# A change to a kernel

A Trainium2 kernel in Tile. Each change is traced through the code before it is run; then its result is given, and at the end why.

## The inputs

From the reference program:

~~~python
kernel_name = 'mk_conv_preact_d4_conv_nchw8_2fc29a'
~~~

The reference program's inputs, by name, type and shape:

~~~text
x: float32 [8192, 8, 16, 16]
L0_conv_core0: float32 [1, 8, 8, 8]
L0_conv_core1: float32 [8, 16, 16, 8]
L0_conv_core2: float32 [8, 16, 16, 1]
L0_conv_bias: float32 [8, 16, 16]
L1_conv_lin_w: float32 [8, 8, 9]
L1_conv_lin_b: float32 [8, 8]
L1_conv_gamma: float32 [8]
L1_conv_beta: float32 [8]
L2_conv_weight: float32 [8, 8, 3, 3]
L2_conv_bias: float32 [8]
L3_conv_weight: float32 [8, 8, 3, 3]
L3_conv_bias: float32 [8]
~~~

## The kernel

This version passes the check below. Parts that the changes do not touch are left out, as marked.

~~~python
from contextlib import ExitStack
import concourse.bass as bass
import concourse.tile as tile
from concourse import bass_isa, mybir
from concourse._compat import with_exitstack
from concourse.masks import make_identity
F32 = mybir.dt.float32
F32R = mybir.dt.float32r
BF16 = mybir.dt.bfloat16
INT8 = mybir.dt.int8
AF = mybir.ActivationFunctionType
ALU = mybir.AluOpType
AX = mybir.AxisListType
PSUM = bass.MemoryType.PSUM
DRAM = bass.MemoryType.DRAM
P = 128
C, H, W = 8, 16, 16
CH = C * H
F = P * W
G = 4
R = 8
NQ = 4
QS = P // NQ
BANK = QS * W
EPS = 1e-5
MAGIC = 12582912.0
KEEP = 15
class InOrder:
    def __init__(self, tc, engine):
        self.tc, self.engine = tc, engine
    def __getattr__(self, name):
        op = getattr(self.engine, name)
        def call(*args, **kwargs):
            return self.tc.keep_in_program_order(op(*args, **kwargs))
        return call
PERIOD = 10.656
PHASE = {"v": 0, "bias": 1.54, "q": 7.7, "c2h1": 12.14, "stz1": 13.11, "z1": 13.14, "c2h0": 13.31, "add1": 16.49,
         "stz": 16.6, "sq": 22.55, "sums": 23.87, "small": 26.9, "sqm": 29.82, "var": 30.26, "pow": 30.35,
         "rows": 31.97, "spread": 34.19, "t": 37.31, "hi": 41.83, "lo": 42.91, "c": 43.38, "edl": 46.57,
         "corr": 47.92, "c3h0a": 49.14, "c3h0b": 49.16, "c3h1a": 52.31, "c3h1b": 52.51, "out0": 53.28, "out1": 53.29}
LEAD = 4
TURN = 6.0
PHASE2 = {"relu": 0.0, "add": 0.3, "sums": 12.6, "rows": 18.9, "spr": 19.2, "sq": 7.5, "red": 13.8, "cp": 14.1, "cen": 20.4,
          "store": 20.7, "sig": 15.0, "pow": 15.3, "rng": 21.6, "top": 21.9, "addv": 0.31}
SHIFT2 = {-5: {"top": 9.4, "relu": -3, "sq": -1.3},
# ... lines 46 to 50 left out
SPLIT = {0: 0.5, 1: 0.5, 2: 0.5, 3: 0.5, -2: 0.25, -1: 0.75, -3: 0.25}
POOL2 = {-4: 0.5, -3: 0.5, -2: 0.5, -1: 0.5, -5: 0.25}
SHARE = 24
PACK0 = [("c0", R * C), ("c1", R * H), ("core2", 2 * R * W), ("bias0", W)]
PACK1 = [("w1", 9 * C), ("core2r", 2 * R * W), ("linb", C), ("gamma", 1), ("beta", 1), ("w2", 9 * C), ("bias2", 1), ("w3", 9 * C), ("bias3", 1)]
PACK2 = [("w2all", C * C * 9), ("w3all", C * C * 9), ("bias2all", C)]
@with_exitstack
def tile_net(ctx: ExitStack, tc: tile.TileContext, xb, xt_in, pack0, pack1, pack2, out):
    nc = tc.nc
    NT = xt_in.shape[0]
    pe, dve, act, pool = (InOrder(tc, e) for e in (nc.tensor, nc.vector, nc.scalar, nc.gpsimd))
    const = ctx.enter_context(tc.tile_pool(name="const", bufs=1))
    dram = ctx.enter_context(tc.tile_pool(name="dram", bufs=1, space=DRAM))
    x1_d = [dram.tile([P, F], F32, name=f"x1_d{t}", tag=f"x1_d{t}") for t in range(NT)]
    y_d = [dram.tile([P, F], F32, name=f"y_d{t}", tag=f"y_d{t}") for t in range(NT)]
    limb_d = [dram.tile([2, QS, 4 * BANK], F32, name=f"limb_d{k}", tag=f"limb_d{k}") for k in range(4)]
    x2_d = [dram.tile([P, F], F32, name=f"x2_d{t}", tag=f"x2_d{t}") for t in range(NT)]
    def load_pack(src, parts, t):
        nc.scalar.dma_start(t, src)
        views, at = {}, 0
        for key, n in parts:
            views[key] = t[:, at:at + n]
            at += n
        return views
    hold = ctx.enter_context(tc.tile_pool(name="hold", bufs=1))
    xs, bs, ys, sqs, (xh,), ex = ([hold.tile([P, F], F32, name=f"{n}{k}") for k in range(m)]
                            for n, m in (("xs", 4), ("bs", 2), ("ys", 2), ("sq", 2), ("xh", 1), ("ex", 2)))
    us = [hold.tile([P, 2 * F], F32, name=f"u{k}") for k in range(2)]
    STAY = 4
# ... lines 80 to 85 left out
    LATE = 6 if NT >= KEEP + STAY + 3 else 0
# ... lines 87 to 89 left out
    def load2(i, what="yx"):
        for k in what:
            if k == "x":
                T2[i]["x"] = x_slots[i % KEEP]
            else:
                T2[i]["y"] = y_stay[i] if i < STAY else y_slots[(i - STAY + 1) % len(y_slots)]
            if i >= STAY:
                nc.sync.dma_start(T2[i][k], (x1_d if k == "x" else y_d)[order2[i]])
    first = ExitStack()
    const1 = first.enter_context(tc.tile_pool(name="const1", bufs=1))
    w0 = load_pack(pack0, PACK0, const1.tile(list(pack0.shape), F32, name="w0"))
    ident = const.tile([P, P], F32, name="ident")
    make_identity(nc, ident)
    mhalf = const.tile([P, G], F32, name="mhalf")
    pool.memset(mhalf, -0.5)
    def blocks(n, value, name):
        t = const.tile([P, P // n], F32, name=name)
        dve.tensor_reduce(t, ident.rearrange("p (j k) -> p j k", k=n), AX.X, ALU.add)
        dve.tensor_scalar(t, t, value, None, ALU.mult)
        return t
    def square_blocks(n, value, name):
        one = blocks(n, value, f"{name}_b")
        t = const.tile([P, P], F32, name=name)
        dve.tensor_copy(t.rearrange("p (j k) -> p j k", k=n), one.unsqueeze(2).to_broadcast([P, P // n, n]))
        return t
    shz = const.tile([P, H + 2], F32, name="shz")
    she = const.tile([P, H + 2], F32, name="she")
# ... lines 117 to 120 left out
    core01 = const1.tile([P, R, CH], F32, name="core01")
    L = {}
    def late_constants(late):
        scratch, rest = ys[1][:, 0:6 * CH], ys[1][:, 6 * CH:]
        w = load_pack(pack1, PACK1, late.tile(list(pack1.shape), F32, name="w1"))
        w.update(load_pack(pack2, PACK2, rest[:, 0:pack2.shape[1]]))
        yield "load"
        def band(wr, sh, dtype, name):
            acc, tmp = (scratch[:, k * 3 * CH:(k + 1) * 3 * CH].rearrange("p (k h) -> p k h", h=H) for k in range(2))
            b = (const1 if name == "1" else const).tile([P, 3, CH], dtype, name=f"band_{name}", tag=f"band_{name}")
            bv = b.rearrange("p k (c h) -> p (k c) h", c=C)
            wr = wr.rearrange("p (k n) -> p k n", k=3)
            for kh in range(3):
                wv = wr[:, kh, :].unsqueeze(2).to_broadcast([P, 3 * C, H])
                mv = sh[:, kh:kh + H].unsqueeze(1).to_broadcast([P, 3 * C, H])
                if kh == 0:
                    dve.tensor_tensor(acc, wv, mv, ALU.mult)
                    continue
                dve.tensor_tensor(tmp, wv, mv, ALU.mult)
                dve.tensor_tensor(bv if kh == 2 else acc, acc, tmp, ALU.add)
            L[f"band{name}"] = b
        odd = const1.tile([P, 2], F32, name="odd")
        dve.tensor_reduce(odd[:, 0:1], ident[:, 1:P:2], AX.X, ALU.add)
        dve.tensor_scalar(odd[:, 1:2], odd[:, 0:1], -2.0, 1.0, ALU.mult, ALU.add)
        high = scratch[:, 0:2 * R * W].bitcast(F32R)
        core2r = L["core2r"] = const1.tile([P, 2 * R * W], F32R, name="core2r")
        dve.tensor_copy(high, w["core2r"])
        dve.tensor_scalar(w["core2r"], w["core2r"], odd[:, 0:1], None, ALU.mult)
        dve.scalar_tensor_tensor(core2r, high.bitcast(F32), odd[:, 1:2], w["core2r"], ALU.mult, ALU.add)
        yield "limbs"
        for k in ("gamma", "beta", "bias2", "bias3"):
            L[k] = const.tile([P, 1], F32, name=k)
            dve.tensor_copy(L[k], w[k])
        L["grp"] = grp = blocks(32, 1.0 / 512, "grp")
        pair = w["bias2all"].rearrange("p (g k) -> p g k", k=C // G)
        dve.tensor_tensor(pair, pair, grp.unsqueeze(2).to_broadcast([P, G, C // G]), ALU.mult)
        mb = const.tile([P, 1], F32, name="mb")
        dve.tensor_reduce(mb, w["bias2all"], AX.X, ALU.add)
        dve.tensor_scalar(mb, mb, 512.0 * G / C, None, ALU.mult)
        dve.tensor_tensor(L["bias2"], L["bias2"], mb, ALU.subtract)
        dve.tensor_tensor(L["bias3"], L["bias3"], mb, ALU.add)
        b1 = L["b1"] = const.tile([P, 1], F32, name="b1")
        dve.tensor_reduce(b1, w["linb"], AX.X, ALU.add)
        band(w["w1"], shz, F32, "1")
        g0, g1, g2 = (L["band1"][:, k] for k in range(3))
        fast = L["fast1"] = const1.tile([P, 6, CH], F32, name="fast1")
# ... lines 167 to 176 left out
        w2max = const.tile([P, 1], F32, name="w2max")
        dve.tensor_reduce(w2max, w["w2all"], AX.X, ALU.max, apply_absolute_value=True)
        sw = L["sw"] = const.tile([P, 1], F32, name="sw")
        dve.reciprocal(sw, w2max)
# ... lines 181 to 192 left out
        mean3 = L["mean3"] = const.tile([P, C], F32, name="mean3")
        dve.tensor_reduce(mean3, w["w3all"].rearrange("p (o n) -> p o n", o=C), AX.X, ALU.add,
                          apply_absolute_value=True)
        dve.tensor_scalar(mean3, mean3, 1.0 / (C * 9), None, ALU.mult)
        own = blocks(16, 1.0, "own")
        dve.tensor_tensor(own, own, mean3, ALU.mult)
        scale3 = L["scale3"] = const.tile([P, 1], F32, name="scale3")
        dve.tensor_reduce(scale3, own, AX.X, ALU.add)
        pos3 = late.tile([P, 9 * C], F32, name="pos3")
# ... lines 202 to 206 left out
        sign3 = L["sign3"] = const.tile([P, 3, CH], F32R, name="sign3")
        dve.tensor_copy(sign3, L["band3"])
        yield "band 3"
        wsum = L["wsum"] = const.tile([P, 2, 32], F32, name="wsum")
# ... lines 211 to 213 left out
        mod32 = const.tile([P, 32], F32, name="mod32")
        dve.tensor_reduce(mod32, ident.rearrange("p (q j) -> p j q", j=32), AX.X, ALU.add)
        quarter = L["quarter"] = blocks(32, 1.0, "quarter")
        gpad = L["gpad"] = const.tile([P, NQ, 32], F32, name="gpad")
        dve.memset(gpad, 0.0)
        gcols = range(0, 16, 16)
        for k in gcols:
            dve.tensor_copy(gpad[:, :, k:k + G], quarter.unsqueeze(1).to_broadcast([P, NQ, G]))
        def select(name, ks, t=None):
            t = L[name] = const.tile([P, CH], F32, name=name) if t is None else t
            tv = t.rearrange("p (g n) -> p g n", g=G)
            a, b = ([mod32[:, G * k:G * k + G].unsqueeze(2).to_broadcast([P, G, CH // G]) for k in ks] + [None])[:2]
            if b is None:
                dve.tensor_copy(tv, a)
            else:
                dve.tensor_tensor(tv, a, b, ALU.add)
        select("sel1", [1])
        L["select"] = select
        select("corr", [2])
        yield "statistics"
    def diagonal(n):
        ts = []
        for k in range(2):
            t = const.tile([P, NQ, 32], F32, name=f"diag_{n}_{k}")
            nc.gpsimd.memset(t, 0.0)
            ts.append(t)
        return ts
    bnst = const.tile([P, NT, 2], F32, name="bnst")
    bnw = const.tile([P, 6], F32, name="bnw")
    gnst = const.tile([P, NT, 2 * G], F32, name="gnst")
    amax = const.tile([P, NT // 4 + 1], F32, name="amax")
    HALVES = [(0, P // 2), (P // 2, P)]
    def samples(t):
        return t.rearrange("p (b w) -> p b w", w=W)
    def over_w(stat, a, b):
        return stat[:, a:b].unsqueeze(2).to_broadcast([P, b - a, W])
    def reduce_w(dst, src, op=ALU.add):
        for a, b in HALVES:
            dve.tensor_reduce(dst[:, a:b], samples(src)[:, a:b], AX.X, op)
    def group_stats(mv, sums, rows, name):
        n = sums.shape[2]
        turned = small.tile([P, 2 * n], F32, name=f"turned_{name}", tag="turned")
        dve.transpose(turned, sums.rearrange("p a n -> p (a n)"))
        dve.tensor_reduce(mv.rearrange("p a m -> p (a m)"), turned.rearrange("p (m k) -> p m k", k=rows), AX.X, ALU.add)
        dve.tensor_scalar(mv, mv, 1.0 / 512, None, ALU.mult)
        sq = small.tile([P, mv.shape[2]], F32, name=f"sq_{name}", tag="sqm")
        dve.tensor_tensor(sq, mv[:, 0], mv[:, 0], ALU.mult)
        dve.scalar_tensor_tensor(mv[:, 1], mv[:, 1], EPS, sq, ALU.add, ALU.subtract)
        pool.tensor_tensor(mv[:, 1], mv[:, 1], mhalf[:, :mv.shape[2]], ALU.pow)
    def group_spread(dst, mv, rows):
        dve.transpose(dst.rearrange("p a n -> p (a n)"),
                      mv.rearrange("p a m -> p (a m)").unsqueeze(2).to_broadcast([P, 2 * mv.shape[2], rows]))
    with first as s:
        small = s.enter_context(tc.tile_pool(name="small1", bufs=3))
        wk = s.enter_context(tc.tile_pool(name="wk", bufs=2))
        ps_u = s.enter_context(tc.tile_pool(name="ps_u", bufs=1, space=PSUM))
        ps_m = s.enter_context(tc.tile_pool(name="ps_m", bufs=3, space=PSUM))
        ps_s = s.enter_context(tc.tile_pool(name="ps_s", bufs=1, space=PSUM))
        T = [dict() for _ in range(NT)]
        stat = ps_s.tile([P, BANK], F32, name="stat", tag="stat")
        spread0 = stat[:, 0:128].rearrange("p (a n) -> p a n", a=2)
        spread1 = stat[:, 128:384].rearrange("p (a n) -> p a n", a=2)
        spreads = [stat[:, a:a + 2 * QS].rearrange("p (a n) -> p a n", a=2) for a in (384, 448)]
        x1n = [const1.tile([P, P, W + 2], F32, name=f"x1n_{k}") for k in range(2)]
        for t in x1n:
            pool.memset(t[:, :, 0:W + 2:W + 1], 0.0)
        xls = [const1.tile([P, F], F32R, name=f"xl{k}") for k in range(2)]
        def load_b(t):
            T[t]["xb"] = bs[t % 2]
            n = F // 2 if t == 0 else F
            for a in range(0, F, n):
                nc.sync.dma_start(T[t]["xb"][:, a:a + n], xb[t][:, a:a + n])
        def load_t(t):
            T[t]["x"] = xs[t % 4]
            nc.sync.dma_start(T[t]["x"], xt_in[t])
        def add_bias(t):
            v = samples(T[t]["x"])
            pool.tensor_tensor(v, v, bias0_t.unsqueeze(1).to_broadcast([P, P, W]), ALU.add)
        NB = 64
        def rows_b(t):
            return t.rearrange("p (n k) -> p n k", k=32)
        def norm_b_square(t):
            T[t]["sqb"] = sqs[1 if t == 1 else 0]
            n = F // 2 if t == 0 else F
            for a in range(0, F, n):
                act.activation(T[t]["sqb"][:, a:a + n], T[t]["xb"][:, a:a + n], AF.Square)
        def norm_b_sums(t):
            sums = small.tile([P, 2, NB], F32, name=f"sumb_{t}", tag="sumb")
            for k, src in ((0, T[t]["xb"]), (1, T[t].pop("sqb"))):
                for a in range(0, NB, NB // 2):
                    dve.tensor_reduce(sums[:, k, a:a + NB // 2], rows_b(src)[:, a:a + NB // 2], AX.X, ALU.add)
            T[t]["sumb"] = sums
        def norm_b_stats(t):
            T[t]["mvb"] = small.tile([P, 2, 4], F32, name=f"mvb_{t}", tag="mvb")
            group_stats(T[t]["mvb"], T[t].pop("sumb"), W, f"b{t}")
        def norm_b_spread(t):
            group_spread(spread0, T[t].pop("mvb"), W)
        def norm_b_apply(t, q=None):
            xb = T[t]["xb"]
            if q in (None, 0):
                T[t]["xn"] = xb if t else ys[0]
            xn = T[t]["xn"]
            n = NB // 2 if q is None else NB // NQ
            for k, op, i in ((0, ALU.subtract, xb), (1, ALU.mult, xn)):
                for a in range(0, NB, n) if q is None else [q * n]:
                    cols = slice(a, a + n)
                    dve.tensor_tensor(rows_b(xn)[:, cols], rows_b(i)[:, cols],
                                      spread0[:, k, cols].unsqueeze(2).to_broadcast([P, n, 32]), op)
        def limbs(t, q):
            cols = slice(q * BANK, (q + 1) * BANK)
            x, d = T[t]["xn"][:, cols], limb_d[(t * NQ + q) % len(limb_d)]
            hi = xh[:, cols].bitcast(F32R)
            act.copy(hi, x)
            pool.tensor_tensor(x.bitcast(F32R), x, hi.bitcast(F32), ALU.subtract)
            for k, half in enumerate((hi.bitcast(F32), x)):
                for i in range(4):
                    nc.sync.dma_start(d[k][:, i * BANK:(i + 1) * BANK], half[32 * i:32 * i + 32])
        def fetch(t, q):
            m = t * NQ + q
            T[t]["xl", q] = xls[m % 2]
            d = limb_d[m % len(limb_d)].rearrange("k r n -> (k r) n")
            pool.dma_start(xls[m % 2], d.unsqueeze(1).to_broadcast([2 * QS, 2, 4 * BANK]))
        def expand(t, q, k):
            if k == 0:
                T[t]["u", q] = us[q % 2].rearrange("p (b n) -> p b n", b=QS)
            pu = ps_u.tile([P, 4, 2, 2 * R * W], F32, name=f"pu_{t}_{q}_{k}", tag="pu")
            if t == 0:
                xv = T[t]["xn"].rearrange("p (n m) -> p n m", m=CH)
                for j in range(2):
                    for i in range(4):
                        rows = slice(32 * i, 32 * i + 32)
                        pe.matmul(pu[:, i, j], xv[rows, (2 * q + k) * 2 + j],
                                  core2[rows].rearrange("p a n -> p (a n)"), start=True, stop=True)
            else:
                xv = T[t]["xl", q].rearrange("p (i n m) -> p i n m", i=4, m=CH)
                for i in range(4):
                    for j in range(2):
                        pe.matmul(pu[:, i, j], xv[:, i, 2 * k + j], L["core2r"], start=True, stop=True)
            act.copy(T[t]["u", q][:, 16 * k:16 * k + 16].rearrange("p b n -> p (b n)"),
                           pu.rearrange("p i j n -> p (i j n)"))
        def main(t, q, between, n0=None):
            u = T[t].pop(("u", q)).rearrange("p b (s n) -> p b s n", s=R)
            po = ps_m.tile([P, BANK], F32, name=f"po_{t}_{q}", tag="mm")
            parts = [(0, QS)] if n0 is None else [(0, n0), (n0, QS)]
            for a, b in parts:
                for r in range(R):
                    for f, args in between.get(r, ()) if b == QS else ():
                        f(*args)
                    pe.matmul(samples(po)[:, a:b], core01[:, r], u[:, a:b, r, :], start=(r == 0), stop=(r == R - 1))
            cols = slice(q * BANK, (q + 1) * BANK)
            x = T[t]["x"]
            dve.tensor_tensor(x[:, cols], po, x[:, cols], ALU.add)
        def norm_sums(t):
            T[t]["s"] = small.tile([P, 2, P], F32, name=f"s_{t}", tag="sums")
            act.activation(sqs[1], T[t]["x"], AF.Square)
            reduce_w(T[t]["s"][:, 0], T[t]["x"])
        def norm_stats(t):
            reduce_w(T[t]["s"][:, 1], sqs[1])
            T[t]["mv"] = small.tile([P, 2, G], F32, name=f"mv_{t}", tag="mv")
            group_stats(T[t]["mv"], T[t].pop("s"), 32, f"a{t}")
        def norm_apply(t):
            group_spread(spread1, T[t].pop("mv"), 32)
            x, xn = samples(T[t]["x"]), x1n[t % 2][:, :, 1:W + 1]
            for a, b in HALVES:
                for k, op, i in ((0, ALU.subtract, x), (1, ALU.mult, xn)):
                    dve.tensor_tensor(xn[:, a:b], i[:, a:b], over_w(spread1[:, k], a, b), op)
        def quarter_stats(t, q):
            cols, x = slice(q * BANK, (q + 1) * BANK), T[t]["x"]
            sums = small.tile([P, 2, QS], F32, name=f"sq_{t}_{q}", tag="sums")
            act.activation(xh[:, cols], x[:, cols], AF.Square)
            for k, src in enumerate((x, xh)):
                dve.tensor_reduce(sums[:, k], samples(src)[:, q * QS:(q + 1) * QS], AX.X, ALU.add)
            T[t]["mv", q] = small.tile([P, 2, 1], F32, name=f"mvq_{t}_{q}", tag="mv")
            group_stats(T[t]["mv", q], sums, 32, f"a{t}_{q}")
        def quarter_apply(t, q):
            spread = spreads[q % 2]
            group_spread(spread, T[t].pop(("mv", q)), 32)
            b = slice(q * QS, (q + 1) * QS)
            x, xn = samples(T[t]["x"])[:, b], x1n[t % 2][:, b, 1:W + 1]
            for k, op, i in ((0, ALU.subtract, x), (1, ALU.mult, xn)):
                dve.tensor_tensor(xn, i, over_w(spread[:, k], 0, QS), op)
        def conv1_scaled(t, q):
            x = x1n[t % 2][:, q * QS:(q + 1) * QS]
            x4, x2 = (wk.tile([P, QS, n], F32, name=f"{k}_{t}_{q}", tag=k, bufs=1) for k, n in (("x4", W), ("x2", W // 2)))
            act.activation(x4, x[:, :, 0:W], AF.Copy, scale=4.0)
            act.activation(x2, x[:, :, 1:W:2], AF.Copy, scale=2.0)
            T[t]["x4", q] = x4, x2
        def conv1_input(t, q):
            x = x1n[t % 2][:, q * QS:(q + 1) * QS]
            x4, x2 = T[t].pop(("x4", q))
            e, r = (wk.tile([P, n, QS, W // 4], F32, name=f"{k}_{t}_{q}", tag=k, bufs=1) for k, n in (("e", 4), ("r", 2)))
            v = wk.tile([P, 6, QS, W // 4], F32, name=f"v_{t}_{q}", tag="v")
# ... lines 406 to 415 left out
        NC = BANK // 4
        def conv1(t, q):
            v = T[t].pop(("v", q))
            pm, po = (ps_m.tile([P, k, NC], F32, name=f"{n}_{t}_{q}", tag="mm") for n, k in (("pm", 4), ("pc", 2)))
            for ps, at in ((pm, 0), (po, 4)):
                for k in range(ps.shape[1]):
                    pe.matmul(ps[:, k], L["fast1"][:, at + k], v[:, at + k], start=True, stop=True)
            m = wk.tile([P, 2, NC], F32, name=f"m_{t}_{q}", tag="m")
            act.activation(m[:, 0], pm[:, 0], AF.Identity, bias=L["b1"], scale=1.0)
            act.copy(m[:, 1], pm[:, 2])
            T[t]["m", q] = m, pm, po
        def conv1_direct(t, q):
            x = x1n[t % 2][:, q * QS:(q + 1) * QS]
            po = ps_m.tile([P, BANK], F32, name=f"pd_{t}_{q}", tag="mm")
            for k in range(3):
                pe.matmul(samples(po), L["band1"][:, k], x[:, :, k:k + W], start=(k == 0), stop=(k == 2))
            act.activation(T[t]["y"][:, q * BANK:(q + 1) * BANK], po, AF.Identity, bias=L["b1"], scale=1.0)
        def conv1_start(t):
            T[t]["y"] = y_of.get(t, ys[t % 2])
            T[t]["bst"] = small.tile([P, NQ, 6], F32, name=f"bst_{t}", tag="bst")
        def conv1_stats(t, q):
            dve.bn_stats(T[t]["bst"][:, q], T[t]["y"][:, q * BANK:(q + 1) * BANK])
            if q == NQ - 1:
                if t not in y_of:
                    nc.sync.dma_start(y_d[t], T[t]["y"])
                dve.bn_aggr(bnst[:, t], T[t]["bst"].rearrange("p q s -> p (q s)"))
                T[t].clear()
        def conv1_output(t, q):
# ... lines 444 to 446 left out
            sd = wk.tile([P, 2, NC], F32, name=f"sd_{t}_{q}", tag="sd", bufs=1)
# ... lines 448 to 451 left out
            ends = wk.tile([P, 2, NC], F32, name=f"ends_{t}_{q}", tag="ends", bufs=1)
# ... lines 453 to 459 left out
        def quarter_of(n, lag):
            t, q = divmod(n - lag, NQ)
            return (t, q) if 0 <= t < NT else None
        load_b(0)
        for t in range(min(3, NT)):
# ... lines 465 to 467 left out
        rest = late_constants(s.enter_context(tc.tile_pool(name="late", bufs=1)))
# ... lines 469 to 471 left out
        c0x = xs[3][:, 0:C * C * H].rearrange("p (n m h) -> p n m h", n=C, m=C)
        pool.tensor_tensor(c0x, w0["c0"].rearrange("p (n m) -> p n m", n=C).unsqueeze(3).to_broadcast([P, C, C, H]),
                           shz[:, 1:H + 1].unsqueeze(1).unsqueeze(1).to_broadcast([P, C, C, H]), ALU.mult)
        norm_b_stats(0)
        cps = ps_u.tile([P, 2 * C, H * R], F32, name="cps", tag="pu")
        for n in range(C):
            pe.matmul(cps[:, n], c0x[:, n].rearrange("p m h -> p (m h)"), w0["c1"], start=True, stop=True)
        c01v = core01.rearrange("p s (n h) -> p n h s", n=C)
        for n in range(0, C, C // 2):
# ... lines 481 to 493 left out
        LAG = NQ + 2
        for n in range(NT * NQ):
            t, q = divmod(n, NQ)
            steps = {}
            def at(r, ok, f, *args):
                if ok:
                    steps.setdefault(r, []).append((f, args))
            def at1(r, f, lag):
                if quarter_of(n, lag):
                    at(r, True, f, *quarter_of(n, lag))
            last, before, ahead = t == NT - 1, t > 0, t + 2 < NT
            if n > 0:
# ... lines 506 to 514 left out
            if n == 0 and NT > 1:
                at(1, True, norm_b_spread, 1)
                at(1, True, norm_b_apply, 1)
                at(1, True, add_bias, 1)
            if q == 0:
                if before and t - 1 not in y_of:
# ... lines 521 to 569 left out
        mps = ps_m.tile([P, BANK], F32, name="mps", tag="mm")
        pe.matmul(mps[:, 0:1], L["avg16"], shift, start=True, stop=True)
        for i in ((t - 1, 2), (t - 1, 3), (t, 0), (t, 1), (t, 2)):
            conv1_stats(*i)
        dve.tensor_scalar(shift, mps[:, 0:1], 1.0 * NT / seen, None, ALU.mult)
        dev = small.tile([P, 2, t], F32, name="dev", tag="turned")
# ... lines 576 to 582 left out
    bn_a = const.tile([P, 1], F32, name="bn_a")
    bn_b = const.tile([P, 1], F32, name="bn_b")
    with tc.tile_pool(name="bn", bufs=1) as bn, tc.tile_pool(name="bnp", bufs=1, space=PSUM) as bnp:
        moments = bnp.tile([P, 2], F32, name="moments")
        for k, src in enumerate((part, last)):
            nc.tensor.matmul(moments, L["avg16"], src, start=(k == 0), stop=(k == 1))
        bvar = bn.tile([P, 2], F32, name="bvar")
        nc.vector.tensor_scalar(bvar[:, 1:2], moments[:, 0:1], moments[:, 0:1], None, ALU.mult)
        nc.vector.scalar_tensor_tensor(bvar[:, 0:1], moments[:, 1:2], EPS, bvar[:, 1:2], ALU.add, ALU.subtract)
        nc.gpsimd.tensor_tensor(bvar[:, 0:1], bvar[:, 0:1], mhalf[:, 0:1], ALU.pow)
        nc.vector.tensor_scalar(nmean, moments[:, 0:1], shift, -1.0, ALU.add, ALU.mult)
        nc.vector.tensor_tensor(bn_a, L["gamma"], bvar[:, 0:1], ALU.mult)
        nc.vector.scalar_tensor_tensor(bn_b, nmean, bn_a, L["beta"], ALU.mult, ALU.add)
    def sums_pe(ps, x, sq):
        for k, src in ((0, x), (1, sq)):
            for w in range(0, W, 4):
                for q in range(NQ):
                    pe.matmul(ps[32 * q:32 * q + 32], L["wsum"][:, k], samples(src)[:, q * QS:(q + 1) * QS, w:w + 4],
                              start=(k == w == 0), stop=(k == 1 and w == W - 4))
    def put_quarter(ps):
        nc.vector.tensor_copy(ps[:, 0:NQ], L["quarter"])
    def stats_pow(mv):
        pool.tensor_tensor(mv[:, G:2 * G], mv[:, G:2 * G], mhalf[:, :G], ALU.pow)
    more = ctx.enter_context(tc.tile_pool(name="more", bufs=1))
    small = ctx.enter_context(tc.tile_pool(name="small", bufs=4))
    kept = {}
    with tc.tile_pool(name="p2", bufs=2) as p2, tc.tile_pool(name="ps2", bufs=2, space=PSUM) as ps2:
        T = T2
        x_slots[STAY + 6:STAY + 6] = [more.tile([P, F], F32, name=f"xk{k}") for k in range(2)]
        y_slots += [p2.tile([P, F], F32, name=f"yk{k}", bufs=1) for k in range(4)]
        psc = ps2.tile([P, 96], F32, name="psc2", tag="psc2", bufs=1)
        kps = ps2.tile([P, BANK], F32, name="kps", tag="gr")[:, 0:CH]
        for k in range(3):
            nc.tensor.matmul(kps, L["gpad"].rearrange("p q j -> p (q j)"), L["band3"][:, k],
                             start=(k == 0), stop=(k == 2))
        ksum = p2.tile([P, 4, P], F32, name="ksum", tag="top")[:, 0]
        nc.vector.tensor_tensor(ksum.rearrange("p (c h) -> p c h", c=C), kps.rearrange("p (c h) -> p c h", c=C),
                                L["mean3"].unsqueeze(2).to_broadcast([P, C, H]), ALU.mult)
        nc.vector.tensor_tensor(L["corr"], L["corr"], ksum, ALU.subtract)
        def operands3():
            part = const.tile([P, 3, G], F32, name="part")
            total = L["total"] = const.tile([P, 3, 32], BF16, name="total")
            dve.memset(total, 0.0)
            dve.tensor_reduce(part.rearrange("p k g -> p (k g)"), L["band2"].rearrange("p k (g n) -> p (k g) n", g=G), AX.X, ALU.add)
            for k in range(0, 3, 2):
                dve.tensor_tensor(part[:, 1], part[:, 1], part[:, k], ALU.add)
                dve.tensor_scalar(part[:, k], part[:, k], -1.0, None, ALU.mult)
            dve.tensor_copy(total[:, :, 0:G], part)
            dve.tensor_tensor(total[:, :, 2 * G:3 * G], part, total[:, :, 0:G], ALU.subtract)
            L["select"]("back2", [3], L["band3"][:, 0])
        def relu2(i):
            y = T[i]["y"]
            act.activation(y, y, AF.Relu, bias=bn_b, scale=bn_a)
        def share(table, i):
            return table.get(i if i < NT // 2 else i - NT, 0)
        def add2(i):
            n = int(F * share(SPLIT, i))
            if n < F:
                pool.tensor_tensor(T[i]["x"][:, n:], T[i]["x"][:, n:], T[i]["y"][:, n:], ALU.add)
        def addv2(i):
            n = int(F * share(SPLIT, i))
            if n:
                dve.tensor_tensor(T[i]["x"][:, :n], T[i]["x"][:, :n], T[i]["y"][:, :n], ALU.add)
        def square2(i):
            T[i]["sq"] = p2.tile([P, F], F32, name=f"sq2_{i}", tag="sq2")
            act.activation(T[i]["sq"], T[i]["x"], AF.Square)
        def sums2(i):
            T[i]["ps"] = ps2.tile([P, P], F32, name=f"gs_{i}", tag="gs")
            sums_pe(T[i]["ps"].rearrange("p (b w) -> p b w", w=4), T[i]["x"], T[i].pop("sq"))
        def stats2(i):
            st = psc[:, 32 + 32 * (i % 2):64 + 32 * (i % 2)]
            red = small.tile([P, 32], F32, name=f"s_c{i}", tag="s")
            dve.tensor_reduce(red, T[i].pop("ps").rearrange("p (b w) -> p b w", w=4), AX.X, ALU.add)
            dve.transpose(st, red)
        def means2(i):
            st, mv = psc[:, 32 + 32 * (i % 2):64 + 32 * (i % 2)], gnst[:, place[order2[i]]]
            T[i]["sq"] = small.tile([P, G], F32, name=f"sq_c{i}", tag="sqm")
            act.copy(mv[:, 0:G], st[:, 0:G])
            act.activation(T[i]["sq"], st[:, 0:G], AF.Square)
        def sigma2(i):
            st, mv = psc[:, 32 + 32 * (i % 2):64 + 32 * (i % 2)], gnst[:, place[order2[i]]]
            dve.scalar_tensor_tensor(mv[:, G:2 * G], st[:, G:2 * G], EPS, T[i].pop("sq"), ALU.add, ALU.subtract)
        def power2(i):
            stats_pow(gnst[:, place[order2[i]]])
        def wide2(i):
            T[i]["wide"] = p2.tile([P, 2 * G, P // G], F32, name=f"wide_{i}", tag="wide")
            act.copy(T[i]["wide"], gnst[:, place[order2[i]]].unsqueeze(2).to_broadcast([P, 2 * G, P // G]))
        def spread2(i):
            wide = T[i].pop("wide")
            T[i]["gb"] = ps = ps2.tile([P, BANK], F32, name=f"gb_{i}", tag="gb")
            if i % 4 == 0:
                T[i]["gr"] = ps2.tile([P, 4, P], F32, name=f"gr_{i}", tag="gr")
                T[i]["top"] = p2.tile([P, 4, P], F32, name=f"top_{i}", tag="top")
            else:
                T[i]["gr"], T[i]["top"] = T[i - 1]["gr"], T[i - 1]["top"]
            for k, dst in enumerate((ps[:, 0:P], T[i]["gr"][:, i % 4])):
                pe.matmul(dst, wide[:, k * G:(k + 1) * G].rearrange("p g n -> p (g n)"), ident, start=True, stop=True)
        def centre2(i):
            x, ps = samples(T[i]["x"]), T[i]["gb"]
            n = P - int(P * share(POOL2, i))
            if n < P:
                mean = small.tile([P, P], F32, name=f"gm_{i}", tag="rows")
                act.copy(mean[:, n:], ps[:, n:P])
                pool.tensor_tensor(x[:, n:], x[:, n:], over_w(mean, n, P), ALU.subtract)
            for a in range(0, n, P // 2):
                b = min(n, a + P // 2)
                dve.tensor_tensor(x[:, a:b], x[:, a:b], over_w(ps, a, b), ALU.subtract)
        def store2(i):
            if NT - KEEP - LATE <= i < NT - LATE:
                kept[order2[i]] = T[i]["x"]
            else:
                nc.sync.dma_start(x2_d[order2[i]], T[i]["x"])
        def range2(i):
            top = T[i]["top"]
            for a, b in HALVES:
                dve.tensor_reduce(top[:, i % 4, a:b], samples(T[i]["x"])[:, a:b], AX.X, ALU.max,
                                  apply_absolute_value=True)
        def top2(i):
            top = T[i]["top"]
            if i % 4 == 3 or i == NT - 2:
                a, b, at = (3, 4, i // 4) if i == NT - 1 else (0, i % 4 + 1, NT // 4 if i == NT - 2 else i // 4)
                dve.tensor_tensor(top[:, a:b], top[:, a:b], T[i]["gr"][:, a:b], ALU.mult)
                dve.tensor_reduce(amax[:, at:at + 1], top[:, a:b].rearrange("p a b -> p (a b)"), AX.X, ALU.max)
        def late2(n):
            k, j = "yx"[n % 2], NT - LATE + n // 2
            T2[j][k] = T[NT - LATE - AHEAD2 - 1 + n]["y"]
            nc.sync.dma_start(T2[j][k], (x1_d if k == "x" else y_d)[order2[j]])
        def when(op, i, more=0.0):
            return TURN * i + PHASE2[op] + SHIFT2.get(i - NT, {}).get(op, 0) + more
        AHEAD2, TURNX = len(y_slots) - 1, KEEP - 3
        for i in range(STAY):
            load2(i)
        for i, k in [(3, "y"), (6, "x"), (4, "y"), (7, "x"), (5, "y"), (6, "y")]:
            load2(STAY + i, k)
        OPS2 = {"relu": relu2, "add": add2, "addv": addv2, "sums": sums2, "rows": wide2, "spr": spread2, "sq": square2,
                "red": stats2, "cp": means2, "cen": centre2, "store": store2, "sig": sigma2, "pow": power2, "rng": range2,
                "top": top2}
# ... lines 720 to 723 left out
        todo2 += [(when("add", NT - LATE - AHEAD2 - 1 + n, .6), late2, (n,)) for n in range(2 * LATE)]
        todo2.append((when("relu", NT // 2, -.3), operands3, ()))
        for _, f, args in sorted(todo2, key=lambda e: e[0]):
            f(*args)
    sx = const.tile([P, 1], F32, name="sx")
    inv = const.tile([P, 1], F32, name="inv")
    pm = const.tile([P, 1], F32, name="pm")
    gm = const.tile([P, 1], F32, name="gm")
    wk = ctx.enter_context(tc.tile_pool(name="wk3", bufs=2))
    cols = wk.tile([P, NT + LEAD, 4 * G], F32, name="cols", bufs=1)
    nc.vector.memset(cols[:, 0:LEAD, 0:3 * G], 0.0)
    nc.vector.memset(cols[:, NT:, 3 * G:4 * G], 0.0)
    nc.scalar.copy(cols[:, LEAD:, 2 * G:3 * G], gnst[:, :, 0:G])
    nc.vector.tensor_reduce(pm, amax, AX.X, ALU.max)
    nc.gpsimd.partition_all_reduce(gm, pm, P, bass_isa.ReduceOp.max)
    nc.vector.reciprocal(sx, gm)
    nc.vector.tensor_scalar(sx, sx, 127.0, None, ALU.mult)
    nc.vector.tensor_scalar(cols[:, 0:NT, 3 * G:4 * G], gnst[:, :, G:2 * G], sx, None, ALU.mult)
    with ExitStack() as s:
        ps_c = s.enter_context(tc.tile_pool(name="ps_c3", bufs=2, space=PSUM))
        ps_s = s.enter_context(tc.tile_pool(name="ps_s3", bufs=1, space=PSUM))
        sq3, t3, z3 = sqs[0], [sqs[1], xh], [y_stay[3][:, h * F // 2:(h + 1) * F // 2] for h in range(2)]
        T, T3 = [dict() for _ in range(NT)], {}
        AHEAD = min(NT, KEEP - 8)
        diag3 = diagonal("d")
        ps_a, ps_r, ps_o = (ps_s.tile([P, BANK], F32, name=f"ps_{n}", tag=n) for n in ("a", "r", "o"))
        r2, r3, o3 = ps_a[:, 0:P], ps_r[:, 0:P], ps_o[:, 0:P]
        put_quarter(ps_a[:, P:2 * P])
        mask, st3, top3 = (ps_a[:, a:a + n] for a, n in ((P, NQ), (P + 32, 32), (P + 64, 4 * G)))
        def load3(i):
            t = order[i]
            if t in kept:
                T[i]["x"] = kept[t]
                return
            T[i]["x"] = x_slots[(NT - KEEP - LATE + i) % KEEP]
            nc.sync.dma_start(T[i]["x"], x2_d[t])
        def halves(t):
            return t.rearrange("p (h n) -> p h n", h=2)
        def column(i, k):
            return cols[:, i + LEAD, k * G:(k + 1) * G]
        def rows3(i):
            if i >= 0:
                dve.scalar_tensor_tensor(column(i, 0), T[i].pop("m"), inv512, column(i, 1), ALU.mult, ALU.mult)
            diag = diag3[i % 2]
            dve.tensor_tensor(diag[:, :, 0:4 * G], cols[:, i + LEAD].unsqueeze(1).to_broadcast([P, NQ, 4 * G]),
                              mask.unsqueeze(2).to_broadcast([P, NQ, 4 * G]), ALU.mult)
            T3[i] = rows = small.tile([P, P], F32, name=f"rows_{i}", tag="rows")
            dve.transpose(rows, diag.rearrange("p q j -> p (q j)"))
        def spread3(i):
            rows = T3.pop(i)
            for k, (dst, sel) in enumerate(((r2, "back2"), (r3, "sel1"), (o3, "corr"))):
                if (i >= 0 if k else i + LEAD < NT):
                    pe.matmul(dst, L[sel], rows, start=True, stop=True)
        def scale2(i):
            x = T[i]["x"]
            v = wk.tile([P, F], INT8, name=f"v_{i}", tag="v")
            for a, b in HALVES:
                dve.tensor_tensor(samples(v)[:, a:b], samples(x)[:, a:b], over_w(r2, a, b), ALU.mult)
            T[i]["v"] = v
        def round2(i):
            q = wk.tile([P, F], BF16, name=f"q_{i}", tag="q")
            act.copy(q, T[i].pop("v"))
            T[i]["q"] = q
        def bias2(i):
            x = T[i]["x"][:, 0:F // 2 + SHARE * W]
            act.activation(x, x, AF.Identity, bias=L["bias2"], scale=1.0)
        def layer2(i, h):
            pc = ps_c.tile([P, 2, BANK], F32, name=f"pq_{i}_{h}", tag="pc")
            for k in range(2):
                pv, xv = samples(pc[:, k]), samples(T[i]["q"])[:, (2 * h + k) * QS:(2 * h + k + 1) * QS]
                pe.matmul(pv, L["band2"][:, 1], xv, start=True, stop=False)
                pe.matmul(pv[:, :, 1:W], L["band2"][:, 0], xv[:, :, 0:W - 1], start=False, stop=False)
                pe.matmul(pv[:, :, 0:W - 1], L["band2"][:, 2], xv[:, :, 1:W], start=False, stop=True)
            T[i]["pq", h] = pc.rearrange("p k n -> p (k n)")
        def first2(i):
            x = halves(T[i]["x"])[:, 0]
            dve.scalar_tensor_tensor(x, T[i].pop(("pq", 0)), inv, x, ALU.mult, ALU.add)
        def third2(i):
            x = halves(T[i]["x"])[:, 1][:, 0:SHARE * W]
            dve.scalar_tensor_tensor(x, T[i]["pq", 1][:, 0:SHARE * W], inv, x, ALU.mult, ALU.add)
        def second2(i):
            act.activation(z3[i % 2][:, SHARE * W:], T[i].pop(("pq", 1))[:, SHARE * W:], AF.Identity, bias=L["bias2"], scale=inv)
        def add2(i):
            x = halves(T[i]["x"])[:, 1][:, SHARE * W:]
            pool.tensor_tensor(x, x, z3[i % 2][:, SHARE * W:], ALU.add)
        def square3(i):
            act.activation(sq3, T[i]["x"], AF.Square)
        def sums3(i):
            T[i]["ps"] = ps_s.tile([P, BANK], F32, name=f"s3_{i}", tag="s3")
            ps = T[i]["ps"][:, 0:P].rearrange("p (b w) -> p b w", w=4)
            qs, xs2 = samples(T[i]["q"]), samples(sq3)
            for a in range(0, W, 4):
                for q in range(NQ):
                    pe.matmul(ps[32 * q:32 * q + 32], L["total"][:, 1], qs[:, q * QS:(q + 1) * QS, a:a + 4],
                              start=(a == 0), stop=False)
            for k, w in ((0, W - 1), (2, 0)):
                for q in range(NQ):
                    pe.matmul(ps[32 * q:32 * q + 32, :, w % 4:w % 4 + 1], L["total"][:, k],
                              qs[:, q * QS:(q + 1) * QS, w:w + 1], start=False, stop=False)
            for a in range(0, W, 4):
                for q in range(NQ):
                    pe.matmul(ps[32 * q:32 * q + 32], L["wsum"][:, 1], xs2[:, q * QS:(q + 1) * QS, a:a + 4],
                              start=False, stop=(a == W - 4))
        def stats3(i):
            red = small.tile([P, 32], F32, name=f"s_{i}", tag="s")
            dve.tensor_reduce(red, T[i].pop("ps")[:, 0:P].rearrange("p (b w) -> p b w", w=4), AX.X, ALU.add)
            dve.transpose(st3, red)
            T[i]["m"] = ps_a[:, P + 8 + G * (i % 2):P + 8 + G * (i % 2) + G]
            dve.tensor_reduce(T[i]["m"], st3[:, 0:4 * G].rearrange("p (k g) -> p g k", g=2 * G)[:, 0:G], AX.X, ALU.add)
        def square_mean3(i):
            T[i]["sqm"] = small.tile([P, G], F32, name=f"sqm_{i}", tag="sqm")
            act.activation(T[i]["sqm"], T[i]["m"], AF.Square, scale=inv512)
        def variance3(i):
            dve.scalar_tensor_tensor(column(i, 1), st3[:, G:2 * G], EPS, T[i].pop("sqm"), ALU.add, ALU.subtract)
        def pow3(i):
            pool.tensor_tensor(column(i, 1), column(i, 1), mhalf[:, :G], ALU.pow)
        def offset3(i):
            T[i]["c"] = small.tile([P, P], F32, name=f"c_{i}", tag="c")
            act.activation(T[i]["c"], o3, AF.Identity, bias=L["bias3"], scale=1.0)
        def scale3(i):
            x = T[i]["x"]
            t = t3[i % 2]
            for a, b in HALVES:
                dve.tensor_tensor(samples(t)[:, a:b], samples(x)[:, a:b], over_w(r3, a, b), ALU.mult)
            T[i]["t"] = t
        def edges(t):
            act.copy(t[:, :, 0:W + 2:W + 1], t[:, :, 1:W + 1:W - 1])
        def high3(i):
            T[i]["hi"] = hi = wk.tile([P, P, W + 2], F32R, name=f"hi_{i}", tag="hi")
            act.copy(hi[:, :, 1:W + 1], samples(T[i]["t"]))
            edges(hi)
        def low3(i):
            hi = T[i]["hi"]
            T[i]["lo"] = lo = wk.tile([P, P, W + 2], F32R, name=f"lo_{i}", tag="lo")
            pool.tensor_tensor(lo[:, :, 1:W + 1], samples(T[i].pop("t")), hi[:, :, 1:W + 1].bitcast(F32), ALU.subtract)
        def add3(i):
            x = samples(T[i]["x"])
            pool.tensor_tensor(x, x, over_w(T[i].pop("c"), 0, P), ALU.add)
        def edges3(i):
            edges(T[i]["lo"])
        def layer3(i, h, m):
            if m == 0:
                T[i]["pf", h] = ps_c.tile([P, 2, BANK], F32, name=f"pf_{i}_{h}", tag="pc")
            pc, t = T[i]["pf", h], T[i]["hi" if m == 0 else "lo"]
            for k in range(2):
                q = 2 * h + k
                tv = t[:, q * QS:(q + 1) * QS]
                for n in range(3):
                    pe.matmul(samples(pc[:, k]), L["sign3"][:, n], tv[:, :, n:n + W],
                              start=(m == n == 0), stop=(m == 1 and n == 2))
        def finish(i, h):
            x = halves(T[i]["x"])[:, h]
            pc = T[i].pop(("pf", h)).rearrange("p k n -> p (k n)")
            dve.scalar_tensor_tensor(x, pc, L["scale3"], x, ALU.mult, ALU.add)
            T[i]["done"] = T[i].get("done", 0) + 1
            if T[i]["done"] == 2:
                nc.sync.dma_start(out[order[i]], T[i]["x"])
                T[i].clear()
        OPS = {"v": scale2, "q": round2, "bias": bias2,
               "c2h0": lambda i: layer2(i, 0), "stz": first2, "c2h1": lambda i: layer2(i, 1), "stz1": third2, "z1": second2,
               "add1": add2, "sq": square3, "sums": sums3, "small": stats3, "sqm": square_mean3, "var": variance3, "pow": pow3,
               "rows": rows3, "spread": spread3, "c": offset3,
               "t": scale3, "hi": high3, "lo": low3, "corr": add3, "edl": edges3,
               "c3h0a": lambda i: layer3(i, 0, 0), "c3h0b": lambda i: layer3(i, 0, 1), "out0": lambda i: finish(i, 0),
               "c3h1a": lambda i: layer3(i, 1, 0), "c3h1b": lambda i: layer3(i, 1, 1), "out1": lambda i: finish(i, 1)}
        todo = [(op, i) for _, op, i in sorted((PERIOD * i + at, op, i) for op, at in PHASE.items()
                                              for i in range(-LEAD if op in ("rows", "spread") else 0, NT))]
        for i in range(AHEAD):
            load3(i)
        inv512 = const.tile([P, 1], F32, name="inv512")
        ready = False
        for op, i in todo:
            if not ready and op not in ("rows", "spread", "v"):
                ready = True
                dve.tensor_tensor(inv, sx, L["sw"], ALU.mult)
                dve.reciprocal(inv, inv)
# ... lines 900 to 903 left out
def kernel(x, L0_conv_core0, L0_conv_core1, L0_conv_core2, L0_conv_bias, L1_conv_lin_w, L1_conv_lin_b,
# ... lines 905 to 908 left out
    def taps(w):
        return np.asarray(w).transpose(1, 2, 3, 0).reshape(C, 9 * C)
    x = np.asarray(x)
    B = x.shape[0]
    NT = B // P
    lin = np.asarray(L1_conv_lin_w).reshape(C, C, 3, 3).transpose(1, 0, 2, 3)
    w2, w3 = np.asarray(L2_conv_weight), np.asarray(L3_conv_weight)
    def rows(a, n):
        return np.repeat(np.asarray(a).reshape(-1, np.asarray(a).shape[-1]), n, axis=0)
    def everywhere(a):
        return np.broadcast_to(np.asarray(a).reshape(1, -1), (P, np.asarray(a).size))
    cores = np.asarray(L0_conv_core0)[0], np.asarray(L0_conv_core1), np.asarray(L0_conv_core2)[..., 0]
    c2 = cores[2].transpose(2, 0, 1).reshape(W, R * W)
    core2 = np.zeros((4, 2, W, 2, R * W), np.float32)
    for b in range(2):
        core2[:, b, :, b] = c2
    core2r = np.zeros((2, 2, W, 2, 2, R * W), np.float32)
    for b in range(2):
        core2r[:, b, :, :, b] = c2[None, :, None]
    parts = {
        "c0": rows(cores[0].transpose(2, 0, 1).reshape(R, C * C), H),
        "c1": cores[1].transpose(0, 2, 1, 3).reshape(R * H, H * R),
        "core2": core2.reshape(P, 2 * R * W),
        "core2r": core2r.reshape(P, 2 * R * W),
        "bias0": np.asarray(L0_conv_bias).reshape(CH, W),
        "w1": rows(taps(lin), H),
        "linb": rows(np.asarray(L1_conv_lin_b).T, H),
        "gamma": rows(np.asarray(L1_conv_gamma).reshape(C, 1), H),
        "beta": rows(np.asarray(L1_conv_beta).reshape(C, 1), H),
        "w2": rows(taps(w2), H),
        "w2all": everywhere(w2),
        "bias2all": everywhere(L2_conv_bias),
        "bias2": rows(np.asarray(L2_conv_bias).reshape(C, 1), H),
        "w3": rows(taps(w3), H),
        "w3all": everywhere(w3),
        "bias3": rows(np.asarray(L3_conv_bias).reshape(C, 1), H),
    }
    data = {
# ... lines 947 to 954 left out
    for name, a in data.items():
        a = np.ascontiguousarray(a)
        arrays[f"in_{name}"] = a
        args.append(nc.dram_tensor(f"in_{name}", a.shape, mybir.dt.from_np(a.dtype), kind="ExternalInput").ap())
    args.append(nc.dram_tensor("out_dram", (NT, P, F), F32, kind="ExternalOutput").ap())
# ... lines 960 to 962 left out
    got = r.results[0]["out_dram"]
    return np.ascontiguousarray(got.reshape(NT, C, H, P, W).transpose(0, 3, 1, 2, 4).reshape(B, C, H, W))
~~~

## The check

Each version is built for the chip and then run in the instruction-level simulator with its race detector on. The run must end, and the outputs must be finite and agree with the reference within bounds. A version can fail by a data race, a semaphore race, a deadlock, NaN or inf, wrong values, a read of memory that it has not written, or a refusal by the build. The simulator fills memory that was never written with NaN and refuses most reads of bytes that still belong to an earlier tile. Tile gives a tile its slot at its first write; tiles of one tag take their slots in the order in which the code first writes them, while other ready work may be reordered; a deadlock over slots is found when the kernel is built.

## Change 1, to the kernel above

~~~diff
--- before.py
+++ after.py
@@ -231,13 +231,6 @@
         L["select"] = select
         select("corr", [2])
         yield "statistics"
-    def diagonal(n):
-        ts = []
-        for k in range(2):
-            t = const.tile([P, NQ, 32], F32, name=f"diag_{n}_{k}")
-            nc.gpsimd.memset(t, 0.0)
-            ts.append(t)
-        return ts
     bnst = const.tile([P, NT, 2], F32, name="bnst")
     bnw = const.tile([P, 6], F32, name="bnw")
     gnst = const.tile([P, NT, 2 * G], F32, name="gnst")
@@ -599,8 +592,6 @@
                 for q in range(NQ):
                     pe.matmul(ps[32 * q:32 * q + 32], L["wsum"][:, k], samples(src)[:, q * QS:(q + 1) * QS, w:w + 4],
                               start=(k == w == 0), stop=(k == 1 and w == W - 4))
-    def put_quarter(ps):
-        nc.vector.tensor_copy(ps[:, 0:NQ], L["quarter"])
     def stats_pow(mv):
         pool.tensor_tensor(mv[:, G:2 * G], mv[:, G:2 * G], mhalf[:, :G], ALU.pow)
     more = ctx.enter_context(tc.tile_pool(name="more", bufs=1))
@@ -745,11 +736,9 @@
         sq3, t3, z3 = sqs[0], [sqs[1], xh], [y_stay[3][:, h * F // 2:(h + 1) * F // 2] for h in range(2)]
         T, T3 = [dict() for _ in range(NT)], {}
         AHEAD = min(NT, KEEP - 8)
-        diag3 = diagonal("d")
         ps_a, ps_r, ps_o = (ps_s.tile([P, BANK], F32, name=f"ps_{n}", tag=n) for n in ("a", "r", "o"))
         r2, r3, o3 = ps_a[:, 0:P], ps_r[:, 0:P], ps_o[:, 0:P]
-        put_quarter(ps_a[:, P:2 * P])
-        mask, st3, top3 = (ps_a[:, a:a + n] for a, n in ((P, NQ), (P + 32, 32), (P + 64, 4 * G)))
+        st3 = ps_a[:, P + 32:P + 64]
         def load3(i):
             t = order[i]
             if t in kept:
@@ -764,16 +753,14 @@
         def rows3(i):
             if i >= 0:
                 dve.scalar_tensor_tensor(column(i, 0), T[i].pop("m"), inv512, column(i, 1), ALU.mult, ALU.mult)
-            diag = diag3[i % 2]
-            dve.tensor_tensor(diag[:, :, 0:4 * G], cols[:, i + LEAD].unsqueeze(1).to_broadcast([P, NQ, 4 * G]),
-                              mask.unsqueeze(2).to_broadcast([P, NQ, 4 * G]), ALU.mult)
-            T3[i] = rows = small.tile([P, P], F32, name=f"rows_{i}", tag="rows")
-            dve.transpose(rows, diag.rearrange("p q j -> p (q j)"))
+            T3[i] = rows = small.tile([P, 32], F32, name=f"rows_{i}", tag="rows3")
+            dve.transpose(rows, cols[:, i + LEAD].unsqueeze(1).to_broadcast([P, 2, 4 * G]))
         def spread3(i):
             rows = T3.pop(i)
             for k, (dst, sel) in enumerate(((r2, "back2"), (r3, "sel1"), (o3, "corr"))):
                 if (i >= 0 if k else i + LEAD < NT):
-                    pe.matmul(dst, L[sel], rows, start=True, stop=True)
+                    for q in range(0, P, 32):
+                        pe.matmul(dst[:, q:q + 32], L[sel][q:q + 32], rows[q:q + 32], start=True, stop=True)
         def scale2(i):
             x = T[i]["x"]
             v = wk.tile([P, F], INT8, name=f"v_{i}", tag="v")
~~~

### Trace

1. Hunks in order.
- Hunk 1 deletes `diagonal`, with its two `const` tiles `diag_d_0/1` of `[P, 4, 32]` and their Pool memsets.
- Hunk 2 deletes `put_quarter`.
- Hunk 3 drops `diag3`, the copy of `quarter` into `ps_a[:, 128:132]`, and the names `mask` and `top3`. `st3` stays at `ps_a[:, 160:192]`.
- Hunk 4 gives `rows` shape `[P, 32]` under the new `small` tag `"rows3"`. One DVE transpose now takes `cols[:, i + LEAD]` broadcast to `[P, 2, 16]`. In `spread3`, each full-K matmul becomes four matmuls of 32 partitions, writing columns 0:32, 32:64, 64:96 and 96:128 of `dst`. The banks touched are those of `ps_a`, `ps_r` and `ps_o`.

2. Is a removed name still needed? In the printed text `diagonal` and `put_quarter` each have one caller, and both calls are removed. `mask` was read only in the old `rows3`, and `top3` nowhere. `L["quarter"]` is still used for `gpad`. Lines 720 to 723 and 900 to 903 are left out, and nothing printed points to a use there. Closed on the printed lines.

3. Does the smaller transpose carry the same numbers? `quarter = blocks(32, 1.0, ...)` gives 1 where p // 32 equals the column. The old diag therefore held `cols[p, j]` only in block q = p // 32. A DVE transpose works on independent 32×32 blocks, so old `rows[32q+j, 32q+p']` was `cols[32q+p', j]`, and the blocks off the diagonal were zero. The new `rows[32q+j, p']` is the same value for j = 0..15, and for j = 16..31 it repeats `cols[32q+p', j-16]` where the old version had zero. Output column 32q+p' formerly summed `sel[k, m] * rows[k, 32q+p']` over all 128 k, with only quadrant q contributing. The new matmul for quadrant q sums just that quadrant. The dense part is equal.

4. Do the repeated entries at j = 16..31 add anything? `mod32[p, j]` is 1 where p % 32 == j.
- `sel1` uses k = 1, so its non-zero rows have p % 32 in 4..7.
- `back2` uses k = 3: rows 12..15.
- `corr` uses k = 2: rows 8..11, then `ksum` is subtracted. `gcols = range(0, 16, 16)` yields only 0, so `gpad` is non-zero at j = 0..3 and `kps` is zero at rows 4..31 of each quadrant.

All three selectors are zero at j ≥ 16, so finite duplicates contribute zero.

5. Are those duplicates finite? Trip i = -4 reads `cols[:, 0]`: columns 0:12 come from `memset(cols[:, 0:LEAD, 0:3 * G], 0.0)`, and 12:16 from the `gnst` times `sx` write over `cols[:, 0:NT, ...]`. A middle trip such as i = 8 reads index 12: group 0 from the preceding `scalar_tensor_tensor`, group 1 from `variance3` and `pow3`, group 2 from the `scalar.copy`, group 3 as before. The last trip i = NT-1 reads index NT+3, whose group 3 is zeroed by `memset(cols[:, NT:, 3 * G:4 * G], 0.0)`. Every byte has a writer under that name.

6. Is the transpose operand legal? The output is `[P, 32]`, the input a broadcast `[P, 2, 16]` with 32 elements per partition. `group_spread` already issues `dve.transpose` with a 2-D output and a 3-D broadcast input of equal element count, in fp32. The input is SBUF with its partitions in dim 0. Nothing in its shape is new.

7. Slots of `"rows3"`: `small` has `bufs=4`, and each tile is 128 bytes per partition. `rows` sits at phase 31.97 and `spread` at 34.19, so tile i is popped before `rows_{i+1}` at +10.656. At most one is live. Space shrinks by the two 512-byte diag tiles and gains four small slots, so no sum is needed.

8. Do the matmul shapes fit? `L[sel][q:q + 32]` is `[32, 128]`, `rows[q:q + 32]` is `[32, 32]`, and `dst[:, q:q + 32]` is `[128, 32]`. The operands start at partitions 0, 32, 64 and 96, which are legal row positions. `start=True` clears has_written bits across the bank but no data, and nothing in these banks is an open accumulation group. `T[i]["m"]` at `ps_a[:, 136:144]` and `st3` keep their values.

9. What orders the four matmuls among themselves? For dst = `r2` at i = 0: q = 0 uses row group 0, q = 32 row group 1, q = 64 group 2, q = 96 group 3. All four write all 128 partitions of columns 0:128 in the single 2 KiB bank of `ps_a`. The Trainium skill's TensorE page says small-K matmuls in distinct row groups run concurrently, starting about 4 ns apart. Its PSUM page says different row tiles may not access the same PSUM bank at the same time, that software must synchronise them, and that two such writes into one bank × quadrant raise a collision, or give silently wrong sums for very narrow outputs. Each output here has 32 fp32 columns, so the error form applies.

10. Does anything close that question? The loop `for q in range(0, P, 32): pe.matmul(...)` has no instruction of another engine between its trips. `InOrder` fixes program order on the PE queue, but finishing in order does not keep two row groups from writing during the same cycles. Tile gives two TensorE instructions only queue order, which does not suffice across row tiles in one PSUM tile. The column slices are disjoint, but the rule is per bank, so that does not help.

11. Comparison with other small-K code: `expand` at t = 0 also slices `xv[rows, ...]` at 32i, but writes `pu[:, i, j]`. There `pu` is `[P, 4, 2, 256]` F32, so one i spans 2 × 256 × 4 = 2048 bytes: each row group has its own bank. `sums_pe` and `sums3` share a bank, but at `ps[32 * q:32 * q + 32]` with full K, which are column tiles on separate partitions and allowed. The new loop has neither separation.

12. How often? Trips i = -4..-1 issue it for `r2` alone, a middle trip for all three destinations, and the last four trips for `r3` and `o3`. The first collision arises at i = -4, between q = 0 and q = 32 in `ps_a`, before any layer-2 output exists.

13. Weighing: values, initialisation, slots, names and shapes all hold. The one fault is the unordered pair of row-tile writes in one bank, present from the first `spread3` on every schedule. The forecast is a PSUM bank conflict reported as a data race; what remains for a pass is that the checker may not treat TensorE row tiles as concurrent.

Verdict before the run: it fails with a data race (chance of passing: 21 in 100).

### Result

The version failed with a data race.

~~~text
PsumBankConflict: PSUM bank conflict (core 0): PE WRITE(ps_a_27043) and the earlier PE WRITE(ps_a_27043) both use PSUM bank 4, partitions 0-31, and nothing orders them: the earlier instruction is PE instruction #9861 and engine PE is only synchronized with PE instructions through #9860. PSUM collision: two Tensor Engine matmuls from different row tiles (stationary operands at SBUF partitions 0 and 32, tiling mode 32x128) write the same PSUM bank quadrant (partitions 0-127 and 0-127) without ordering. The PE array runs different row tiles of one tiling mode concurrently; on trn2 this is NRT error 1004 (PSUM_COLLISION) at 4 or more fp32 columns per matmul and silently wrong sums at 1-2 columns.
Prior Instruction I-27049 :  PE Matmult wait:S[DVE_49]>=4992 out=[dt.float32@ps_a_27043_set:[[512, 128], [1, 32]]] in=[dt.float32@rows_-4_27047_set:[[32, 32], [1, 32]], dt.float32@band_3_740_set:[[384, 32], [1, 128]]] start_tensor_calc=True stop_tensor_calc=True tile_size=(32, 128) tile_position=(0, 0) 
Current Instruction I-27050 :  PE Matmult out=[dt.float32@ps_a_27043_set+32:[[512, 128], [1, 32]]] in=[dt.float32@rows_-4_27047_set+1024:[[32, 32], [1, 32]], dt.float32@band_3_740_set+12288:[[384, 32], [1, 128]]] start_tensor_calc=True stop_tensor_calc=True tile_size=(32, 128) tile_position=(32, 0) 
~~~

## Trying a fix

Steps 9 and 10 found it: the message's `rows_-4` matmuls #9860 and #9861, tile positions (0, 0) and (32, 0), write `ps_a` in bank 4 unordered. The repair needs one full-K matmul per destination; masking the small transpose with `L["quarter"]` supplies its right operand.

~~~diff
--- before.py
+++ after.py
@@ -754,12 +754,14 @@
             if i >= 0:
                 dve.scalar_tensor_tensor(column(i, 0), T[i].pop("m"), inv512, column(i, 1), ALU.mult, ALU.mult)
-            T3[i] = rows = small.tile([P, 32], F32, name=f"rows_{i}", tag="rows3")
+            rows = small.tile([P, 32], F32, name=f"rows_{i}", tag="rows3")
             dve.transpose(rows, cols[:, i + LEAD].unsqueeze(1).to_broadcast([P, 2, 4 * G]))
+            T3[i] = wide = small.tile([P, P], F32, name=f"quads_{i}", tag="rows")
+            dve.tensor_tensor(wide.rearrange("p (q j) -> p q j", q=NQ), rows.unsqueeze(1).to_broadcast([P, NQ, 32]),
+                              L["quarter"].unsqueeze(2).to_broadcast([P, NQ, 32]), ALU.mult)
         def spread3(i):
             rows = T3.pop(i)
             for k, (dst, sel) in enumerate(((r2, "back2"), (r3, "sel1"), (o3, "corr"))):
                 if (i >= 0 if k else i + LEAD < NT):
-                    for q in range(0, P, 32):
-                        pe.matmul(dst[:, q:q + 32], L[sel][q:q + 32], rows[q:q + 32], start=True, stop=True)
+                    pe.matmul(dst, L[sel], rows, start=True, stop=True)
         def scale2(i):
             x = T[i]["x"]
~~~

Each destination again gets one 128-partition matmul, so no two row tiles meet in its bank. Block q of the masked operand holds the small transpose only in quadrant q; elsewhere it is finite data times zero. The tile uses the existing four-slot tag `"rows"`, and four 128-byte slots replace two 512-byte tiles. The remaining risks are the transpose's broadcast input, which the first run did not compare by value, and a fault hidden by the early stop. Chance of passing: 91 in 100.

The patched version passed the check.

The run passed: the patch cures the fault, since one row tile writes each destination, and the smaller transpose and the dropped `diagonal` and `put_quarter` stay. It gives up the four-matmul split and, against change 1, adds a DVE product and a `[P, P]` tile per trip, both of which the kernel before change 1 also had. The patched version was not run on a chip. "matmuls #9860 and #9861" is wrong: the earlier write is #9861, and #9860 is how far PE is synchronized.

## Why change 1 failed

The deciding rule stands in the Trainium skill's PSUM page and in the message: different row tiles of one tiling mode run concurrently and may not write one bank × quadrant together, whatever columns each takes. Before the change, `pe.matmul(dst, L[sel], rows, start=True, stop=True)` protected these lines: K=128 is one row tile.

A chip would be harmed too (not run): the same page gives error 1004 at 4 or more fp32 columns.

The trace in hindsight. The forecast was right. Steps 9, 10 and 12 decided it and hold. The result settles the doubt left in step 13, whether the checker treats row tiles as concurrent: it does. Step 2 rested partly on left-out lines; the patched version also lacks the removed names, and it passed. The first run stopped at the conflict and left the value argument of steps 3 to 5 untested. The patched version keeps the `[P, 32]` transpose with its duplicates at j = 16..31, and its outputs agree with the reference within bounds; the values of the four-matmul form itself were never compared. The first comparison in step 11 also holds: `pu[:, i, j]` gives each row group 2048 bytes, its own bank.

To carry over. When a change splits a full-K matmul into partition slices that fall in different row tiles of one tiling mode, check that no two row tiles write one PSUM bank × quadrant unless a wait or an explicit drain orders them; a bank for each row tile is the simple way. Disjoint columns of one bank and program order on PE do not separate them.
